# A change to a kernel

A Trainium2 kernel in raw Bass. Each change is traced through the code before it is run; then its result is given, and at the end why.

## The inputs

The reference program's inputs, by name, type and shape:

~~~text
x: float32 [3125, 256]
src: int32 [53125]
dst: int32 [53125]
edge_attr_3: float32 [53125, 3]
L0_gnn_W: float32 [256, 256]
L0_gnn_a_src: float32 [8, 32]
L0_gnn_a_dst: float32 [8, 32]
L0_gnn_edge_W: float32 [256, 3]
L0_gnn_edge_b: float32 [256]
L0_gnn_bias: float32 [256]
L1_gnn_W1l: float32 [256, 256]
L1_gnn_b1l: float32 [256]
L1_gnn_W1r: float32 [256, 256]
L1_gnn_W2l: float32 [256, 256]
L1_gnn_b2l: float32 [256]
L1_gnn_W2r: float32 [256, 256]
L1_gnn_W3l: float32 [256, 256]
L1_gnn_b3l: float32 [256]
L1_gnn_W3r: float32 [256, 256]
L2_gnn_W: float32 [256, 256]
L2_gnn_b: float32 [256]
L3_gnn_W0: float32 [256, 256]
L3_gnn_al0: float32 [4, 64]
L3_gnn_ar0: float32 [4, 64]
L3_gnn_b0: float32 [256]
L3_gnn_W1: float32 [256, 256]
L3_gnn_al1: float32 [4, 64]
L3_gnn_ar1: float32 [4, 64]
L3_gnn_b1: float32 [256]
~~~

## The kernel

This version passes the check below. Parts that the changes do not touch are left out, as marked.

~~~python
import concourse.bass as bass
from concourse import mybir
from contextlib import ExitStack
F32 = mybir.dt.float32
I32 = mybir.dt.int32
BF16 = mybir.dt.bfloat16
F16 = mybir.dt.float16
ALU = mybir.AluOpType
ACT = mybir.ActivationFunctionType
AX = mybir.AxisListType
N, E, D = 3125, 53125, 256
P = 128
FC = D // P
TILES = -(-E // P)
TILES += -TILES % 32
PAD_E = TILES * P
NPAD = -(-N // (5 * P)) * 5 * P
CW = 4 * P
CHUNKS = [(0, P)] + [(lo, CW) for lo in range(P, NPAD, CW)]
NCH = len(CHUNKS)
# ... lines 21 to 25 left out
TW = D + 16
T = 8
NG = TILES // T
SLOTS = T + 1
LAYERS = [("gat_edge", 8, D + 16), ("sum", 0, D), ("sum", 0, D), ("sum", 0, D), ("sum", 0, D),
          ("gat", 4, D + 8), ("gat", 4, D + 8)]
NL = len(LAYERS)
ATT = [l for l in range(NL) if LAYERS[l][0] != "sum"]
# ... lines 34 to 52 left out
TABLES_ASIDE = 16 * 4
ASIDE = 16 * 3 * 4
SUM_BUFS = 4
PENS = 3 * P + 1
TQ = TILES // 4
PARTS = 3
LANDED_BEFORE = {l: 16 * T * NG // SUM_BUFS * ATT.index(l) for l in ATT}
PACK = 4
PACKS = TILES // PACK
SPAN = 36
KEYS = ROWS * SPAN
CP = 14
NCK = -(-PACKS // CP)
CC = CP * SPAN
HQ = 5
NQ = ROWS // HQ
PACKS_OF = [min(CP, PACKS - c * CP) for c in range(NCK)]
PIECE = HQ * CC // 2
# ... lines 71 to 76 stand in the diff
    return isinstance(g, int) and g == NG - 1
def gnn_program(nc, a, out, stop):
    last_stage = NL - 1 if stop is None else stop
    ctx = ExitStack()
    with ctx:
        def sb(name, shape, dt=F32):
            return ctx.enter_context(nc.sbuf_tensor(name, shape, dt))
        def sem(name):
            return ctx.enter_context(nc.semaphore(name))
        xT = sb("xT", [P, FC, NPAD])
        rT = sb("rT", [P, FC, NPAD])
        acc = sb("acc", [P, FC, WIDE])
        den = sb("den", [9, WIDE])
        inv = sb("inv", [9, 2, CW])
        std = sb("std", [P, 2, 8])
        floor = sb("floor", [9, 1])
        norm = sb("norm", [P, NPAD])
        w_table = [sb(f"w_table{s}", [P, FC, TW if s in (0, 5, 6) else D]) for s in range(NL)]
# ... lines 95 to 97 left out
        w_enc = sb("w_enc", [4 * PARTS * PARTS, D], BF16)
# ... lines 99 to 109 left out
        src_idx = sb("src_idx", [P, TILES], I32)
        dst_idx = sb("dst_idx", [P, TILES], I32)
        base = sb("base", [P, NG], I32)
        last = sb("last", [1, NG], I32)
        windows = sb("windows", [1, NG], I32)
        local = sb("local", [P, TILES])
# ... lines 116 to 118 left out
        off = sb("off", [P, TILES])
        in_row = sb("in_row", [P, TILES])
        lo_of = sb("lo_of", [P, TILES], F16)
        iota16 = sb("iota16", [P, KEYS], F16)
        more_upto = sb("more_upto", [P, PACKS])
        more_before = sb("more_before", [P, PACKS])
        more_total = sb("more_total", [P, 1], I32)
        more_at = sb("more_at", [P, 16])
        rows = sb("rows", [P, 4 * T * TW])
        spread = sb("spread", [P, ROWS * P])
        attr_all = spread[:, 0:2 * T * P]
        high_rows = spread[:, 2 * T * P:3 * T * P].bitcast(BF16)
        high_row = high_rows.rearrange("p (h e) -> p h e", h=2)
        near = sb("near", [P, 2, T, 4 * PARTS], BF16)
        split = sb("split", [P, 2, 4, 4 * PARTS], BF16)
        left = sb("left", [P, 2, 4, 4])
        gat_pen_row = sb("gat_pen_row", [1, SEGS * 2 * 4 * SLOTS])
        edge_pen_row = sb("edge_pen_row", [1, 4 * 8 * SLOTS])
        perm = sb("perm", [33, 2, 4, SLOTS])
        edge_perm = sb("edge_perm", [65, 2, 8, SLOTS])
        tile_base = sb("tile_base", [1, TILES], I32)
        edge_turned = attr_all.rearrange("p (b t e) -> p b t e", b=2, t=T)
        low = rT[:, :, :].rearrange("p f n -> p (f n)")
# ... lines 142 to 150 stand in the diff
        w_edge_rest = early[0:4, 4608:4608 + D]
        w_edge_part = early[0:4, 4608 + D:4608 + D + PARTS * D // 2].bitcast(BF16).rearrange("p (k n) -> p k n", k=PARTS)
        turned_hot = attr_all[:, 0:T * P].bitcast(BF16).rearrange("p (b t e) -> p b t e", b=2, t=T)
        gat_hot = [attr_all[:, T * P:2 * T * P].rearrange("p (t n) -> p t n", t=T),
                   w_roots[:, 0:T * P].rearrange("p (t n) -> p t n", t=T)]
        gat_sums = w_roots[:, T * P:T * P + 2 * (D + 4)].rearrange("p (b d) -> p b d", b=2)
        near_all = norm[:, 0:TILES * 2 * PARTS].bitcast(BF16).rearrange("p (t w) -> p t w", t=TILES)
        near_of_tile = rows[0:TQ, 2 * T * TW:2 * T * TW + 2 * P * 4 * PARTS].bitcast(BF16).rearrange("p (j w) -> p j w", j=4)
        xp = [low[:, k * ROWS * P:(k + 1) * ROWS * P].bitcast(BF16).rearrange("p (t d) -> p t d", t=ROWS) for k in range(2)]
        xp.append(spread[:, :].bitcast(BF16).rearrange("p (t d) -> p t d", t=ROWS))
        ring = [rows[:, q * PIECE:(q + 1) * PIECE].bitcast(F16).rearrange("p (h c) -> p h c", h=HQ) for q in range(NQ)]
        adj_stage = [x[:, 0:ROWS * CC // 2].bitcast(F16).rearrange("p (h c) -> p h c", h=ROWS) for x in (low, early)]
        key_hot = [norm[:, k * KEYS // 2:(k + 1) * KEYS // 2].bitcast(F16) for k in range(KEY_BUFS - 1)]
        key_hot.append(spread[:, 2 * T * P:2 * T * P + KEYS // 2].bitcast(F16))
        src_tile = spread[:, 2560:2560 + TILES].bitcast(I32)
        key = spread[:, 2560:2560 + TILES]
        whole = spread[:, 2560 + TILES:2560 + TILES + PACKS].bitcast(I32)
        lo_hot = [spread[:, b * LO_TILES * P // 2:(b + 1) * LO_TILES * P // 2].bitcast(F16).rearrange("p (t n) -> p t n", t=LO_TILES)
# ... lines 169 to 194 left out
        def tb(w, b):
            at = 4 * FC * CW + CW + b * 4 * w
            return rows[:, at:at + 4 * w].rearrange("p (k w) -> p k w", k=4)
        dst_by_group = rT[0:NG, 0, 0:T * P].bitcast(I32)
        in_tile = rT[0:NG, 0, T * P:T * P + T * P // 2].bitcast(BF16)
        first_of_tile = rT[0:NG, 0, 2 * T * P + 16:2 * T * P + 24].bitcast(I32)
# ... lines 201 to 203 left out
        ps = ctx.enter_context(nc.psum_tensor("ps", [P, 8, 512], F32))
        h_ps = ps[:, 0:2, 0:TW]
# ... lines 206 to 218 left out
        gat_ex_ps = [ps[:, 1, b * 4 * T:(b + 1) * 4 * T].rearrange("p (t h) -> p t h", t=T) for b in range(2)]
        gat_max_ps = ps[0:32, 1, 128:256]
        gat_ps = [ps[:, 2 + b, 0:D] for b in range(2)]
        gat_den_ps = [ps[0:4, 2 + b, D:D + P] for b in range(2)]
        edge_den_ps = [ps[0:9, 2 + b, D:D + P] for b in range(2)]
        gat_node_ps = [ps[:, 6 + b, 0:D + 4] for b in range(2)]
        edge_node_ps = [ps[:, 6 + b, 0:TW] for b in range(2)]
        tables = {l: nc.dram_tensor(f"table{l}", (NPAD, LAYERS[l][2]), F32, kind="Internal").ap() for l in ATT}
        scores = {l: nc.dram_tensor(f"scores{l}", (NPAD, 4 * PARTS), BF16, kind="Internal").ap() for l in (5, 6)}
        in_tiles = nc.dram_tensor("in_tiles", (NG, T * P), BF16, kind="Internal").ap()
        attr_parts = nc.dram_tensor("attr_parts", (4 * PARTS * PARTS, PAD_E), BF16, kind="Internal").ap()
        w_edge_parts = nc.dram_tensor("w_edge_parts", (PARTS, 4, D), BF16, kind="Internal").ap()
        pen_ends = nc.dram_tensor("pen_ends", (2, TILES), F32, kind="Internal").ap()
        adjacency = nc.dram_tensor("adjacency", (NCK * NQ * P, HQ * CC), F16, kind="Internal").ap()
        inverse_degrees = nc.dram_tensor("inverse_degrees", (1, NPAD), F32, kind="Internal").ap()
        pen_rows = nc.dram_tensor("pen_rows", (TILES, PENS), F32, kind="Internal").ap()
        loaded = sem("loaded")
# ... lines 236 to 246 stand in the diff
        seg_landed = [sem("seg_landed0"), sem("seg_landed1")]
        gat_seg_landed = [sem(f"gat_seg_landed{j}") for j in range(SEGS)]
        seg_free = sem("seg_free")
        tables_ready = sem("tables_ready")
        aside = sem("aside")
        tables_aside = sem("tables_aside")
        indices_loaded = sem("indices_loaded")
        acc_cleared = sem("acc_cleared")
        attr_split = sem("attr_split")
        turned_hot_ready = sem("turned_hot_ready")
        er_ready = sem("er_ready")
        msg_ready = sem("msg_ready")
        split_step = sem("split_step")
        split_ready = sem("split_ready")
        near_gathered = sem("near_gathered")
        near_turned = sem("near_turned")
        near_held = sem("near_held")
        near_copied = sem("near_copied")
        enc_ready = sem("enc_ready")
        enc_copied = sem("enc_copied")
# ... lines 267 to 315 left out
        key_used = sem("key_used")
# ... lines 317 to 328 left out
        class Steps:
# ... lines 330 to 341 left out
            def wait(self, at):
                self.eng.wait_ge(self.s, at)
# ... lines 344 to 349 left out
        def wait_alone(eng, s, value):
            eng.wait_ge(s, value)
            eng.sem_inc(passed, 1)
        def pair_loop(eng, step):
            for par in range(2):
                step(par, 0, par)
            with eng.Fori(1, NG // 2 - 1) as i:
                for par in range(2):
                    step(2 * i + par, i, par)
            for par in range(2):
                step(NG - 2 + par, NG // 2 - 1, par)
        class Turns:
# ... lines 362 to 364 left out
            def now(self):
                return self.eng.snap(self.reg, min_val=0, max_val=NL * (NG + PACKS + N // P + 1))
# ... lines 367 to 379 left out
        def tables_stored(eng, c):
            if c >= 0 and c // NCH in SUMS:
                eng.wait_ge(parts_ready, c - NCH + 1)
            elif c >= 0:
                eng.wait_ge(stored[c % 2], STORES[c + 1][c % 2])
        def layer_done(eng, l):
            if l in ATT:
                eng.wait_ge(added, NG * (ATT.index(l) + 1) + 1)
                eng.wait_ge(windows_done, NG * (ATT.index(l) + 1))
            else:
                eng.wait_ge(layer_added, l)
        def store_tables(sp, s):
            last = s == last_stage
            for i, (lo, n) in enumerate(CHUNKS):
# ... lines 394 to 396 left out
                to = out if last else tables[s + 1]
# ... lines 398 to 405 left out
        def src_rows(l, par):
            W = LAYERS[l][2]
            at = par * T * TW
            return rows[:, at:at + T * W].rearrange("p (t w) -> p t w", t=T)
# ... lines 410 to 415 left out
        def gat_loop(eng, step, chain=None, per=0):
            def alone(g):
                step(g, g // SUM_BUFS, g % SUM_BUFS)
                if chain:
                    chain.flat()
            for g in range(SUM_BUFS):
                alone(g)
            body = 2 * SUM_BUFS
            with eng.Fori(0, NG // body - 1) as i:
                if chain:
                    chain.enter(i, 2 * per)
                for j in range(body):
                    step(body * i + SUM_BUFS + j, 2 * i + 1 + j // SUM_BUFS, j % SUM_BUFS)
                if chain:
                    chain.leave(NG // body - 1)
            for g in range(NG - body, NG):
                alone(g)
        def tables_landed(eng, l, par, h):
            if l == 0:
                eng.wait_ge(seg_landed[par], SEG_LOADS[l] * (h + 1))
            else:
                eng.wait_ge(gat_seg_landed[par], SEG_LOADS[l] * (NG // SEGS * (l - 5) + h + 1))
        def next_group(j, h, ahead):
            return (j + ahead) % SUM_BUFS, h + (j + ahead) // SUM_BUFS
        def pair_of(j, h):
            return j % 2, 2 * h + j // 2
        def edge_pe(pe, l, turns, sum_turns):
            mm = nc.tensor.matmul
            H = 8
            TH = T * H
            HS = H * SLOTS
            pe.wait_ge(row_out, ROWS * (l + 1))
            pe.wait_ge(tables_aside, TABLES_ASIDE)
            pe.wait_ge(aside, ASIDE + 16)
            def encode(m, j, h, q):
                par, turn = pair_of(j, h)
                if q == 0:
                    pe.wait_ge(attr_landed[par], 16 * (turn + 1))
                if not (q == 0 and isinstance(m, int) and m == 0):
                    pe.wait_ge(enc_copied, 4 * m + q)
                for i in range(2):
                    k = 2 * q + i
# ... lines 458 to 463 stand in the diff
                pe.wait_ge(span_landed[q], 32 * (m + 1))
                if not (q == 0 and isinstance(m, int) and m == 0):
                    pe.wait_ge(prod_ready, 4 * m + q)
                for i in range(2):
                    k = 2 * q + i
                    ins = mm(ps[:, i, 0:TW], edge_turned[:, par, k, :], spans[:, k, :], start=True, stop=True)
                ins.then_inc(h_ready, 1)
            def turn_scores(n):
                if not (isinstance(n, int) and n == 0):
                    pe.wait_ge(resc_copied, n)
                wait_alone(pe, al_ready, n + 1)
                nc.tensor.transpose(alT_ps[0:TH, :], al3[:, 0:TH], ident[:, :]).then_inc(alT_ready, 1)
            def edges(n):
                wait_alone(pe, scans_ready, n + 1)
                for j, ends in ((0, fwd[0:TH + 1, P - 1:P]), (1, bwd[0:TH + 1, 0:1])):
                    ins = mm(edge_ps[:, j * HS:(j + 1) * HS], ends, edge_perm[:, j, :, :].rearrange("p h s -> p (h s)"),
                             start=True, stop=True)
# ... lines 481 to 494 left out
            def sum_tiles(par, b, ks):
                for k in ks:
                    ins = mm(edge_node_ps[par], edge_hot[par][:, k, :], src_rows(l, b)[:, k, 0:TW],
# ... lines 498 to 522 left out
            def step(g, h, j):
                n = None if is_last(g) else g + 1
                m = None if n is None or is_last(n) else n + 1
                of_m = (m, *next_group(j, h, 2))
# ... lines 527 to 569 left out
        def adjacency_pe(pe):
            mm = nc.tensor.matmul
            pe.wait_ge(row_out, ROWS)
            for j in range(PACKS):
                if j >= 4:
                    pe.wait_ge(adj_copied, 2 * (j - 3))
                for k in range(PACK):
# ... lines 577 to 581 left out
                    for h, (at, end) in enumerate(HALVES):
                        ins = mm(adj_ps[j % 4][:, h, 0:(end - at) * SPAN], lo, hot[:, at * SPAN:end * SPAN],
                                 start=k == 0, stop=k == PACK - 1)
                    ins.then_inc(key_used, 1)
            pe.wait_ge(adj_copied, 2 * PACKS)
        def sum_pe(pe, l, turns, sum_turns):
            mm = nc.tensor.matmul
            pe.wait_ge(row_out, ROWS * (l + 1))
            for c in range(NCK):
# ... lines 591 to 593 left out
                for q in range(NQ):
# ... lines 595 to 597 left out
                    for i in range(HQ):
                        t = HQ * q + i
                        for f in range(FC):
                            for k in range(PARTS):
                                ins = mm(chunk_ps[c % 2][:, f, 0:width], xp[k][:, t, f * P:(f + 1) * P], ring[q][:, i, 0:width],
                                         start=t == 0 and k == 0, stop=t == ROWS - 1 and k == PARTS - 1)
                    ins.then_inc(piece_used, 1)
            def window(w):
                pe.wait_ge(more_ready, turns.now() + 1)
                for k in range(PACK):
                    for h, (at, end) in enumerate(HALVES):
                        ins = mm(more_adj_ps[:, h, 0:(end - at) * SPAN], more_lo_hot[:, k, :], more_key_hot[:, k, at * SPAN:end * SPAN],
# ... lines 610 to 613 left out
                for t in range(ROWS):
                    for f in range(FC):
                        for k in range(PARTS):
                            ins = mm(more_ps[:, f, :], xp[k][:, t, f * P:(f + 1) * P], of_tile[:, t, :],
                                     start=t == 0 and k == 0, stop=t == ROWS - 1 and k == PARTS - 1)
# ... lines 619 to 622 left out
        def gat_pe(pe, l, turns, sum_turns):
# ... lines 624 to 626 left out
            ag, gl = NG * ATT.index(l), NG * (l - 5)
            pe.wait_ge(row_out, ROWS * (l + 1))
            def spread_scores(n, j, h):
# ... lines 630 to 632 left out
                for k in range(T):
                    for part in range(PARTS):
                        ins = mm(er_ps[:, k * H:(k + 1) * H], turned_hot[:, par, k, :],
                                 near[:, par, k, part * H:(part + 1) * H], start=part == 0, stop=part == PARTS - 1)
# ... lines 637 to 688 left out
            def step(g, h, j):
# ... lines 690 to 693 left out
                if n is not None:
                    edges(n)
                    if not is_last(n):
                        spread_scores(n + 1, *next_group(j, h, 2))
# ... lines 698 to 707 left out
            for j in range(4):
                if j > 1:
                    pe.wait_ge(near_held, 4 * (l - 5) + j - 1)
                for w in range(4 * PARTS):
                    ins = mm(near_ps[j % 2][:, w // 4, w % 4, :], near_of_tile[:, j, :].rearrange("p (n w) -> p n w", w=4 * PARTS)[:, :, w],
# ... lines 713 to 723 left out
        def node_pe(pe, s):
# ... lines 725 to 740 left out
            def factors(i):
# ... lines 742 to 746 left out
                elif i > 0:
# ... lines 748 to 828 left out
        def edge_act(act, l):
# ... lines 830 to 846 left out
            def encoded(m, q):
                at = 4 * m + q
                act.wait_ge(enc_ready, at + 1)
                if not (isinstance(at, int) and at < 2):
                    act.wait_ge(prod_ready, at - 1)
                nc.scalar.activation(enc[:, q % 2, :, :].rearrange("p t (h d) -> p t h d", h=H)[:, :, :, 1:HEAD],
                                     enc_ps.rearrange("p t (h d) -> p t h d", h=H), ACT.Relu).then_inc(enc_copied, 1)
# ... lines 854 to 863 left out
            def node_sums_out(g, j):
                act.wait_ge(node_ready, g + 1)
                nc.scalar.activation(edge_sums[:, j % 2, 0:D].rearrange("p (h d) -> p h d", h=H),
                                     edge_node_ps[j % 2][:, H:TW].rearrange("p (h d) -> p h d", h=H)[:, :, 1:HEAD], ACT.Copy)
                nc.scalar.activation(edge_sums[:, j % 2, D:D + 9], edge_node_ps[j % 2][:, 0:9], ACT.Copy).then_inc(node_copied, 1)
            def step(g, h, j):
                n = None if is_last(g) else g + 1
                m = None if n is None or is_last(n) else n + 1
                b = (j + 1) % SUM_BUFS
# ... lines 873 to 888 left out
            nc.scalar.activation(enc.rearrange("p b t (h d) -> p (b t h) d", h=H)[:, :, 0:1], unit[:, :].unsqueeze(2).broadcast_to([P, 4 * H, 1]), ACT.Copy)
# ... lines 890 to 898 left out
        def gat_act(act, l):
            H = 4
            TH = T * H
            ag, gl = NG * ATT.index(l), NG * (l - 5)
# ... lines 903 to 921 left out
            def step(g, h, j):
# ... lines 923 to 928 left out
                if not is_last(g):
                    weights(g + 1, (j + 1) % SUM_BUFS)
# ... lines 931 to 940 left out
        def adjacency_act(act):
            act.wait_ge(tables_aside, TABLES_ASIDE)
            for j in range(PACKS):
# ... lines 944 to 948 left out
                act.wait_ge(key_used, PACK * (j + 1))
# ... lines 950 to 953 left out
        def node_act(act, s):
# ... lines 955 to 969 left out
            def middle(i):
# ... lines 971 to 974 left out
                if s == 3:
                    ins = nc.scalar.activation(norm[:, lo:lo + n], norm[:, lo:lo + n], ACT.Sqrt)
# ... lines 977 to 1013 left out
                    middle(x + 1)
                    if x >= 2:
                        rows_out(x - 2, 1)
            else:
                for i in range(NCH):
                    roots_out(i)
                    rows_out(i, 0)
                    middle(i + 1)
                    rows_out(i, 1)
        def edge_dve(dve, l, ch, turns, sum_turns):
            V = nc.vector
            H = 8
            TH = T * H
            HS = H * SLOTS
            node_reg = dve.alloc_register(f"node{l}")
            grid = lambda x: x[:, 0:TH].rearrange("p (t h) -> p t h", h=H)
            def turned_hots(x, j, h):
                par, turn = pair_of(j, h)
# ... lines 1032 to 1042 stand in the diff
                dve.wait_ge(prod_ready, 4 * m + q + 1)
                V.tensor_reduce(grid(al)[:, 2 * q:2 * q + 2, :], prod[:, q % 2, :, :].rearrange("p t (h d) -> p t h d", h=H),
                                AX.X, ALU.add).then_inc(reduced, 1)
            def edge_scores(n, b, h):
                dve.wait_ge(reduced, 4 * n + 4)
                rows_landed(dve, l, b, h)
                ch.then(V.tensor_tensor(grid(al), grid(al), src_rows(l, b)[:, :, 0:H], ALU.add))
                V.scalar_tensor_tensor(al3[:, 0:TH], al[:, 0:TH], 0.2, al[:, 0:TH], ALU.mult, ALU.max).then_inc(al_ready, 1)
            def scans(n, j, h):
                par, turn = pair_of(j, h)
                tables_landed(dve, l, par, turn)
                dve.wait_ge(alT_ready, n + 1)
                aT, pn = alT_ps[0:TH, :], pens[0:TH, par, 0:P + 1]
                V.tensor_tensor_scan(fwd[0:TH, :], pn[:, 0:P], aT, -BIG, ALU.add, ALU.max)
                V.tensor_tensor_scan(bwd[0:TH, ::-1], pn[:, 1:P + 1][:, ::-1], aT[:, ::-1], -BIG, ALU.add,
                                     ALU.max).then_inc(scans_ready, 1)
            def carry(n, par):
                dve.wait_ge(last_ready, n + 1)
# ... lines 1061 to 1080 left out
            def messages(g, b, half):
# ... lines 1082 to 1084 left out
                z = x[:, :, H:TW].rearrange("p t (h d) -> p t h d", h=H)[:, :, :, 1:HEAD]
                V.tensor_tensor(z, z, x[:, :, 0:H].unsqueeze(3).broadcast_to([P, 4, H, D // H]), ALU.mult).then_inc(msg_ready, 1)
            def rescale_node(g, par):
# ... lines 1088 to 1093 left out
                V.tensor_tensor(col, col, resc_f[par][:, :].unsqueeze(2), ALU.mult)
                dcol = den[0:H, bass.ds(node, 1)]
                V.tensor_tensor(dcol, dcol, resc_h[par][0:H, :], ALU.mult).then_inc(rescaled, 1)
# ... lines 1097 to 1101 left out
            def add_group(g, par):
# ... lines 1103 to 1107 left out
                def window(w):
# ... lines 1109 to 1115 left out
                    V.tensor_copy(edge_sums[:, par, 0:D].rearrange("p (h d) -> p h d", h=H),
                                  edge_node_ps[par][:, H:TW].rearrange("p (h d) -> p h d", h=H)[:, :, 1:HEAD])
# ... lines 1118 to 1126 left out
            def step(g, h, j):
                n = None if is_last(g) else g + 1
                m = None if n is None or is_last(n) else n + 1
                of_n, of_x = next_group(j, h, 1), next_group(j, h, 3)
# ... lines 1131 to 1135 left out
                if m is not None:
                    products(m, 0)
                if n is not None:
                    edge_scores(n, *of_n)
                messages(g, j, 1)
                if m is not None:
                    reductions(m, 0)
                if n is not None:
                    scans(n, *of_n)
                if m is not None:
                    products(m, 1)
                if n is not None:
                    carry(n, of_n[0] % 2)
                if m is not None:
                    reductions(m, 1)
                    products(m, 2)
                if n is not None:
                    maxima(n, of_n[0] % 2)
                if m is not None:
# ... lines 1155 to 1161 stand in the diff
            V.memset(bwd[TH:TH + 1, :], 1.0)
            ch.then(V.memset(edge_row, 0.0))
            ch.then(V.memset(edge_row[:, 0, :, 0:1], -BIG))
# ... lines 1165 to 1171 stand in the diff
            products(1, 0)
            edge_scores(0, 0, 0)
            reductions(1, 0)
            scans(0, 0, 0)
            products(1, 1)
            carry(0, 0)
            reductions(1, 1)
# ... lines 1179 to 1185 stand in the diff
            add_group(NG - 1, 1)
        def adjacency_dve(dve):
            V = nc.vector
            def lo_hots(b):
                if b > 1:
                    dve.wait_ge(key_used, LO_TILES * (b - 1))
                V.tensor_tensor(lo_hot[b % 2], iota16[:, 0:P].unsqueeze(1).broadcast_to([P, LO_TILES, P]),
                                lo_of[:, b * LO_TILES:(b + 1) * LO_TILES].unsqueeze(2).broadcast_to([P, LO_TILES, P]),
                                ALU.is_equal).then_inc(lo_made, 1)
            lo_hots(0)
            for t in range(TILES):
                if t % LO_TILES == LO_TILES // 2 and t // LO_TILES + 1 < TILES // LO_TILES:
                    lo_hots(t // LO_TILES + 1)
                if t >= KEY_BUFS:
                    dve.wait_ge(key_used, t - KEY_BUFS + 1)
                V.tensor_scalar(key_hot[t % KEY_BUFS], iota16[:, :], key[:, t:t + 1], None, ALU.is_equal).then_inc(key_made, 1)
        def sum_dve(dve, l, turns, sum_turns, more_turns):
# ... lines 1203 to 1212 left out
            def weigh(j, node):
# ... lines 1214 to 1216 left out
                V.tensor_tensor(weighed[j % 3], sums(j), norm[:, bass.ds(node, SPAN)].unsqueeze(1).broadcast_to([P, FC, SPAN]),
                                ALU.mult).then_inc(window_weighed, 1)
# ... lines 1219 to 1237 left out
            def window(w):
# ... lines 1239 to 1250 left out
                turn, back, keys = more_at[:, 2:3], more_at[:, 3:4], more_at[:, 4:8]
                early_by, late_by = more_at[:, 8:12], more_at[:, 12:16]
                then(V.tensor_tensor(turn, of_w, more_before[:, bass.ds(j, 1)], ALU.subtract))
                then(V.tensor_scalar(back, turn, -float(SPAN), None, ALU.mult))
                then(V.tensor_scalar(keys, off[:, bass.ds(j * PACK, PACK)], back, None, ALU.add))
                V.tensor_scalar(early_by, keys, 0.0, 4.0 * KEYS, ALU.is_lt, ALU.mult)
                then(V.tensor_scalar(late_by, keys, float(SPAN), float(KEYS), ALU.is_ge, ALU.mult))
# ... lines 1258 to 1260 left out
                then(V.scalar_tensor_tensor(at_of, turn, float(SPAN), pack[:, bass.ds(j, 1)], ALU.mult, ALU.add))
# ... lines 1262 to 1265 left out
                at = V.value_load(at_of[0:1, :], min_val=0, max_val=N)
# ... lines 1267 to 1272 left out
                win = acc[:, :, bass.ds(at, SPAN)]
                if mean:
                    then(V.tensor_tensor(weighed[0], more_ps, norm[:, bass.ds(at, SPAN)].unsqueeze(1).broadcast_to([P, FC, SPAN]), ALU.mult))
# ... lines 1276 to 1284 left out
        def gat_dve(dve, l, ch, turns, sum_turns):
# ... lines 1286 to 1289 left out
            ag, gl = NG * ATT.index(l), NG * (l - 5)
# ... lines 1291 to 1296 left out
            def edge_scores(n, b, h):
# ... lines 1298 to 1300 left out
                V.scalar_tensor_tensor(al3[:, 0:TH], al[:, 0:TH], 0.2, al[:, 0:TH], ALU.mult, ALU.max).then_inc(al_ready, 1)
# ... lines 1302 to 1318 left out
            def maxima(n, at):
# ... lines 1320 to 1322 left out
                for j, into in ((0, gat_max_ps), (1, segmax[0:TH, :])):
                    ch.then(V.scalar_tensor_tensor(into, gat_pens[at][0:TH, P + 1 + j * P:2 * P + 1 + j * P],
# ... lines 1325 to 1329 left out
            def messages(g, b, half):
# ... lines 1331 to 1333 left out
                V.tensor_tensor(x[:, :, 0:D].rearrange("p t (h d) -> p t h d", h=H), x[:, :, 0:D].rearrange("p t (h d) -> p t h d", h=H),
                                gat_ex_ps[b % 2][:, 4 * half:4 * half + 4, :].unsqueeze(3).broadcast_to([P, 4, H, D // H]), ALU.mult).then_inc(msg_ready, 1)
            def rescale_node(g, par):
# ... lines 1337 to 1340 left out
                V.tensor_tensor(col, col, gat_resc_ps.unsqueeze(2), ALU.mult)
                dcol = den[0:H, bass.ds(node, 1)]
                V.tensor_tensor(dcol, dcol, resc_h[par][0:H, :], ALU.mult).then_inc(rescaled, 1)
# ... lines 1344 to 1371 left out
            def step(g, h, j):
                n = None if is_last(g) else g + 1
                b, hn = next_group(j, h, 1)
# ... lines 1375 to 1379 left out
                if n is not None:
                    scans(n, b)
                    if not is_last(n):
                        turned_hots(n + 1, *next_group(j, h, 2))
# ... lines 1384 to 1403 left out
            add_group(NG - 1, 1)
        def node_dve(dve, s, ch):
# ... lines 1406 to 1409 left out
            rows_of = slice(0, 9 if s == 0 else LAYERS[s][1])
# ... lines 1411 to 1416 left out
            def reciprocals(i):
# ... lines 1418 to 1420 left out
                x = inv[rows_of, i % 2, 0:n]
                if s == 0 and i > 1:
                    dve.wait_ge(deg_held[i % 2], 16 * (i // 2))
                ch.then(V.tensor_scalar(x, den[rows_of, lo:lo + n], floor[rows_of, :] if s == 0 else 1e-30, None, ALU.max))
                V.reciprocal(x, x).then_inc(inv_ready, 1)
            def inputs(i):
# ... lines 1427 to 1434 left out
                if s in ATT:
                    ch.then(V.tensor_tensor(x, acc[:, :, lo:lo + n], ps[:, 0:FC, 0:n], ALU.mult))
# ... lines 1437 to 1444 left out
                elif s == 3:
                    V.tensor_scalar(norm[:, lo:lo + n], ps[:, 0, 0:n], 1.0, None, ALU.add).then_inc(to_act, 1)
                    V.tensor_tensor(x, acc[:, :, lo:lo + n], xT[:, :, lo:lo + n], ALU.add).then_inc(v_ready, 1)
                else:
                    V.tensor_tensor(x, acc[:, :, lo:lo + n], both(norm[:, lo:lo + n]), ALU.mult).then_inc(to_act, 1)
# ... lines 1450 to 1466 left out
            def diagonals(i):
# ... lines 1468 to 1471 left out
                V.scalar_tensor_tensor(diag[:, 0:n].rearrange("p (k n) -> p k n", k=nk),
                                       ident[:, :].unsqueeze(1).broadcast_to([P, nk, P]), float(D),
                                       std[:, i % 2, 4:4 + nk].unsqueeze(2).broadcast_to([P, nk, P]),
                                       ALU.mult, ALU.mult).then_inc(diag_ready, 1)
            def normed(i):
# ... lines 1477 to 1479 left out
                ins = V.tensor_tensor(x, u[i % 2][:, :, 0:n], both(ps[:, 2, 0:n]), ALU.mult)
                if s == 3 and not last:
# ... lines 1482 to 1484 left out
                    ins = V.tensor_tensor(scaled[i % 2][:, :, 0:n], x, both(norm[:, lo:lo + n]), ALU.mult)
                ins.then_inc(st_ready, 1)
            def inverse_root(i):
                if s == 3:
                    lo, n = CHUNKS[i]
                    dve.wait_ge(from_act, fb + i + 1)
                    ch.then(V.reciprocal(norm[:, lo:lo + n], norm[:, lo:lo + n]))
# ... lines 1492 to 1509 left out
            elif s == 5:
# ... lines 1511 to 1527 left out
        def _(sp):
# ... lines 1529 to 1534 left out
            for n, s in enumerate((0, 5, 6)):
                sp.dma_start(part[n][:, :, 0:D], a[f"w_out{s}"].rearrange("(k p) i -> p k i", p=P)).then_inc(score_loaded[min(n, 1)], 16)
                sp.dma_start(part[n][:, 0, D:D + 4], a[f"score_cols{s}"]).then_inc(score_loaded[min(n, 1)], 16)
                if s == 0:
                    for k in range(FC):
                        sp.dma_start(w_table[0][:, k, 8:TW].rearrange("p (h d) -> p h d", h=8)[:, :, 1:HEAD],
# ... lines 1541 to 1544 left out
            load_index(dst_idx[:, :], a["dst_idx"])
# ... lines 1546 to 1566 left out
            for k in range(PARTS):
                for j in range(PARTS):
                    at = 4 * (PARTS * k + j)
                    sp.dma_start(attr_parts[at:at + 4, :].rearrange("c (b n) -> (c b) n", n=ATTR), attr_part[:, k, :]).then_inc(aside, 16)
# ... lines 1571 to 1573 left out
            sp.dma_start(w_enc[:, :], w_edge_parts.rearrange("k c d -> (k c) d").unsqueeze(0).broadcast_to([PARTS, PARTS * 4, D])
# ... lines 1575 to 1581 left out
            def inverses_out():
# ... lines 1583 to 1587 left out
                sp.dma_start(norm[:, :], inverse_degrees[0:1, :].partition_broadcast(P)).then_inc(norm_loaded, 16)
            def load_adjacency(l):
                for c in range(NCK):
                    for q in range(NQ):
                        at = NQ * c + q
                        if c > 0:
                            sp.wait_ge(piece_used, NQ * NCK * (l - 1) + at - NQ + 1)
                        elif q < 3:
                            sp.wait_ge(row_ready, ROWS * (l + 1))
                        else:
                            sp.wait_ge(parts_ready, NCH * l)
                        made, to = adjacency[at * P:(at + 1) * P, :], ring[q].rearrange("p h c -> p (h c)")
                        if PACKS_OF[c] < CP:
                            made = made.rearrange("p (h c) -> p h c", h=HQ)[:, :, 0:PACKS_OF[c] * SPAN]
                            to = ring[q][:, :, 0:PACKS_OF[c] * SPAN]
                        sp.dma_start(to, made).then_inc(piece_landed[q], 16)
            def high_of(x, par):
                sp.dma_start(high_row[:, par, :], in_tiles[bass.ds(x, 1), :].partition_broadcast(P)).then_inc(high_landed[par], 16)
            def edge_tables(x, h, par):
                early = isinstance(x, int) and x < 2
                if isinstance(x, int) and x == 0:
                    high_of(0, 0)
                    high_of(1, 1)
                elif not is_last(x):
                    sp.wait_ge(edge_turned_ready, x)
                    high_of(x + 1, 1 - par)
                if not early:
                    sp.wait_ge(enc_ready, 4 * x - 4)
# ... lines 1616 to 1624 stand in the diff
                sp.wait_ge(seg_free, x + 1)
                sp.dma_start(pens[0:T * 8, par, :], pen_rows[bass.ds(x * T, T), :].unsqueeze(1).broadcast_to([T, 8, PENS])
                             ).then_inc(seg_landed[par], 16)
                for j in range(2):
                    at = (2 * par + j) * 8 * SLOTS
                    sp.dma_start(edge_pen_row[0:1, at:at + 8 * SLOTS].rearrange("o (h s) -> o h s", h=8)[:, :, 1 - j:SLOTS - j],
                                 pen_ends[j:j + 1, bass.ds(x * T, T)].unsqueeze(1).broadcast_to([1, 8, T])
                                 ).then_inc(seg_landed[par], 16)
            for l in ATT:
                if l >= n_edge_layers:
                    break
                kind, H, _ = LAYERS[l]
                def seg(g, j, l=l, H=H):
                    done = NG * ATT.index(l) + 2
                    sp.wait_ge(seg_free, done if isinstance(g, int) else done - SEGS + g + 1)
                    sp.dma_start(gat_high[j], in_tiles[bass.ds(g, 1), :].partition_broadcast(P)).then_inc(gat_seg_landed[j], 16)
                    sp.dma_start(gat_pens[j][0:T * H, :],
                                 pen_rows[bass.ds(g * T, T), :].unsqueeze(1).broadcast_to([T, H, PENS])).then_inc(gat_seg_landed[j], 16)
                    for k in range(2):
                        at = (2 * j + k) * H * SLOTS
                        sp.dma_start(gat_pen_row[0:1, at:at + H * SLOTS].rearrange("o (h s) -> o h s", h=H)[:, :, 1 - k:SLOTS - k],
# ... lines 1646 to 1655 left out
                else:
# ... lines 1657 to 1661 left out
                    with sp.Fori(1, NG // SEGS) as i:
# ... lines 1663 to 1667 left out
        def _(pool):
# ... lines 1669 to 1676 left out
            def band(x, pattern, base, mult, width, base2=None):
                one_left.then(nc.gpsimd.memset(x, 1.0))
                one_left.then(nc.gpsimd.affine_select(out=x, in_=x, compare_op=ALU.is_ge, fill=0.0,
                                                      base=base, pattern=pattern, channel_multiplier=mult))
                one_left.then(nc.gpsimd.affine_select(out=x, in_=x, compare_op=ALU.is_ge, fill=0.0, base=width - 1 - base,
                                                      pattern=[[-s, n] for s, n in pattern], channel_multiplier=-mult))
# ... lines 1683 to 1691 left out
            for rest, part_of in ((attr_rest, attr_part), (w_edge_rest, w_edge_part)):
                for k in range(PARTS):
                    splitting.then(nc.gpsimd.tensor_copy(part_of[:, k, :], rest))
                    if k < PARTS - 1:
                        splitting.then(nc.gpsimd.tensor_tensor(rest, rest, part_of[:, k, :], ALU.subtract))
            pool.sem_inc(attr_split, 1)
            def split_rows(l):
                for i, (lo, n) in enumerate(CHUNKS):
                    nk, b, at = n // P, (NCH * l + i) % 2, lo // P
                    wait_alone(pool, row_out, ROWS * l + at + nk)
                    x = tb(D, b)[:, 0:nk, :]
                    to = [xp[k][:, at:at + nk, :] for k in range(PARTS)]
# ... lines 1704 to 1713 left out
                    splitting.then(nc.gpsimd.tensor_copy(to[:, :, 0:4], er))
                    splitting.then(nc.gpsimd.tensor_tensor(rest[:, 0, :, :], er, to[:, :, 0:4], ALU.subtract))
                    splitting.then(nc.gpsimd.tensor_copy(to[:, :, 4:8], rest[:, 0, :, :]))
                    splitting.then(nc.gpsimd.tensor_tensor(rest[:, 1, :, :], rest[:, 0, :, :], to[:, :, 4:8], ALU.subtract))
                    nc.gpsimd.tensor_copy(to[:, :, 8:12], rest[:, 1, :, :]).then_inc(split_ready, 1)
            for l in range(n_edge_layers):
                kind = LAYERS[l][0]
                if kind == "sum":
                    split_rows(l)
                    continue
                ag = NG * ATT.index(l)
                if kind == "gat":
                    split_scores(l)
                for c in (NCH * (l + 1) - 2, NCH * (l + 1) - 1):
                    tables_stored(pool, c)
                if kind == "gat":
                    for j in range(4):
# ... lines 1731 to 1736 stand in the diff
                        wait_alone(pool, near_turned, 4 * (l - 4))
                    if l == 0 and g == SUM_BUFS:
                        wait_alone(pool, adj_stored[1], ADJ_STORED)
                        nc.gpsimd.memset(acc[:, :, :], 0.0).then_inc(acc_cleared, 1)
                    if g >= SUM_BUFS:
                        wait_alone(pool, rows_free, ag + g - SUM_BUFS + 1)
                    for k in range(T):
                        if kind == "gat" and g > 0 and k == T // 2:
                            wait_alone(pool, er_ready, NG * (l - 5) + g)
                        pool.indirect_dma_start(
                            src_rows(l, par)[:, k, :], None, tables[l][:, :],
                            bass.IndirectOffsetOnAxis(ap=src_idx[:, g * T + k:g * T + k + 1], axis=0)
# ... lines 1749 to 1754 stand in the diff
            pe.wait_ge(consts, CONSTS)
            def score_weights(n, cols, m):
                for k in range(FC):
                    ins = mm(ps[:, m, 0:cols] if n == 0 else ps[:, 1 + n, m * cols:(m + 1) * cols],
                             part[n][:, k, m * P:(m + 1) * P], st[:, k, n * 16:n * 16 + cols], start=k == 0, stop=k == 1)
                return ins
            pe.wait_ge(score_loaded[0], 64)
            pe.wait_ge(built, 1)
            for m in range(FC):
                ins = score_weights(0, 16, m)
            ins.then_inc(built_pe, 1)
            pe.wait_ge(score_loaded[1], 64)
            pe.wait_ge(built, 2)
            for n in (1, 2):
                for m in range(FC):
                    ins = score_weights(n, 8, m)
            ins.then_inc(built_pe, 1)
# ... lines 1772 to 1781 left out
        def _(act):
# ... lines 1783 to 1786 left out
            for l in range(n_edge_layers):
                if LAYERS[l][0] == "gat_edge":
                    edge_act(act, l)
                elif LAYERS[l][0] == "gat":
# ... lines 1791 to 1793 left out
        def _(dve):
# ... lines 1795 to 1803 left out
            def score_columns(n, H):
                for j in range(2):
                    for k in range(FC):
                        ins = V.tensor_scalar(st[:, k, 16 * n + j * H:16 * n + (j + 1) * H], head_col[H][:, k, :],
                                              part[n][:, 0, D + 2 * j + k:D + 2 * j + k + 1], None, ALU.mult)
# ... lines 1809 to 1815 left out
            for m in range(FC):
                V.tensor_copy(w_table[0][:, m, 0:8], ps[:, m, 0:8])
                ins = V.tensor_copy(w_table[0][:, m, 8:TW].rearrange("p (h d) -> p h d", h=8)[:, :, 0:1], ps[:, m, 8:16].unsqueeze(2))
# ... lines 1819 to 1822 left out
            V.tensor_tensor(by_group(local), by_group(dst_idx), base[:, :].unsqueeze(2).broadcast_to([P, NG, T]), ALU.subtract)
# ... lines 1824 to 1829 left out
            V.scalar_tensor_tensor(lo_of[:, :], src_tile, -float(P), src_idx[:, :], ALU.mult, ALU.add)
            ch.then(V.tensor_tensor(by_pack(off), by_pack(dst_idx), pack[:, :].unsqueeze(2).broadcast_to([P, PACKS, PACK]), ALU.subtract))
            ch.then(V.scalar_tensor_tensor(in_row[:, :], src_tile, float(SPAN), off[:, :], ALU.mult, ALU.add))
            ch.then(V.tensor_scalar(key[:, :], off[:, :], float(SPAN), float(KEYS), ALU.is_ge, ALU.mult))
# ... lines 1834 to 1836 left out
            ch.then(V.tensor_scalar(whole, more_upto[:, :], 1.0 / SPAN, None, ALU.mult))
            ch.then(V.tensor_copy(more_before[:, :], whole))
            ch.then(V.scalar_tensor_tensor(more_upto[:, :], more_before[:, :], -float(SPAN), more_upto[:, :], ALU.mult, ALU.add))
# ... lines 1840 to 1847 left out
            V.tensor_tensor(of_tile(in_tile), of_tile(dst_by_group), first_of_tile.unsqueeze(2).broadcast_to([NG, T, P]), ALU.subtract)
            V.tensor_scalar(tile_at[:, :].unsqueeze(2), seg_of_tile[:, :, 1:2], NPAD - P, 4 * PARTS, ALU.min, ALU.mult)
            V.tensor_scalar(tile_base[:, :], dst_idx[0:1, :], NPAD - P, None, ALU.min)
            for at, x, y in ((0, slice(1, P + 2), slice(0, P + 1)), (P + 1, slice(1, P + 1), slice(0, 1)),
                             (2 * P + 1, slice(1, P + 1), slice(P + 1, P + 2))):
                a, b = seg_of_tile[:, :, x], seg_of_tile[:, :, y]
                ins = V.tensor_tensor(pens_of_tile[:, :, at:at + a.shape[2]], a, b.broadcast_to(list(a.shape)), ALU.not_equal)
# ... lines 1855 to 1862 left out
            V.tensor_scalar(ends_of_tile, ends_of_tile, -BIG, None, ALU.mult)
            ch.then(V.tensor_scalar(pens_of_tile, pens_of_tile, -BIG, None, ALU.mult))
# ... lines 1865 to 1878 left out
            for l in range(n_edge_layers):
# ... lines 1880 to 1882 left out
                elif LAYERS[l][0] == "gat":
# ... lines 1884 to 1889 left out
INS = (["xT", "src_idx", "dst_idx", "base_row", "biases", "w_edge", "attrT"] + [f"w_table{s}" for s in range(NL)]
       + ["w_root1", "w_root2", "w_root3"] + [f"{n}{s}" for s in (0, 5, 6) for n in ("w_out", "score_cols")]
       + ["dst_groups", "dst_seg", "last_row", "pack_row", "last_pack_row"])
def lay_out(x, src, dst, edge_attr_3, **w):
# ... lines 1894 to 1900 left out
    o["src_idx"] = src_p.reshape(TILES, P).T
    o["dst_idx"] = dst_p[1:-1].reshape(TILES, P).T
# ... lines 1903 to 1906 left out
    o["dst_groups"] = dst_p[1:-1].reshape(NG, T * P)
    seg = np.stack([dst_p[t * P:t * P + P + 2] for t in range(TILES)])
    o["dst_seg"] = seg
    attr = np.asarray(edge_attr_3)
    o["attrT"] = np.zeros((4, PAD_E), attr.dtype)
    o["attrT"][:3, :E] = attr.T
# ... lines 1913 to 1943 left out
~~~

## The check

Each version is built for the chip and then run in the instruction-level simulator with its race detector on. The run must end, and the outputs must be finite and agree with the reference within bounds. A version can fail by a data race, a semaphore race, a deadlock, NaN or inf, wrong values, a read of memory that it has not written, or a refusal by the build. The simulator fills memory that was never written with NaN and refuses most reads of bytes that still belong to an earlier tile.

## Change 1, to the kernel above

~~~diff
--- before.py
+++ after.py
@@ -71,6 +71,7 @@
 HALVES = ((0, 13), (13, ROWS))
 KEY_BUFS = 8
 LO_TILES = 16
+SPREAD = 3
 ADJ_STORED = 16 * NCK // 2
 MORE_STEPS = 11
 def is_last(g):
@@ -142,9 +143,10 @@
         edge_hot = [low[:, b * T * P:(b + 1) * T * P].rearrange("p (t n) -> p t n", t=T) for b in range(2)]
         edge_sums = low[:, 2 * T * P:2 * T * P + 2 * (9 + D)].rearrange("p (b d) -> p b d", b=2)
         spans = low[:, 2592:2592 + T * TW].rearrange("p (t w) -> p t w", t=T)
+        target = norm[:, 2080:2080 + 4 * TW].rearrange("p (b t w) -> p b t w", b=2, t=2)
         enc = low[:, 4768:4768 + 4 * 8 * HEAD].rearrange("p (b t d) -> p b t d", b=2, t=2)
         prod = norm[:, 0:4 * 8 * HEAD].rearrange("p (b t d) -> p b t d", b=2, t=2)
-        attr = norm[0:4 * PARTS * PARTS, 1280:1280 + T * P].bitcast(BF16).rearrange("p (b e) -> p b e", b=2)
+        attr = norm[0:4 * PARTS * PARTS, 1056:1056 + T * P].bitcast(BF16).rearrange("p (b e) -> p b e", b=2)
         early = acc[:, :, :].rearrange("p f n -> p (f n)")
         attr_rest = early[:, 0:ATTR]
         attr_part = early[:, ATTR:ATTR + PARTS * ATTR // 2].bitcast(BF16).rearrange("p (k n) -> p k n", k=PARTS)
@@ -236,11 +238,12 @@
         consts = sem("consts")
         built = sem("built")
         src_landed = [sem(f"src_landed{b}") for b in range(SUM_BUFS)]
-        span_landed = [sem(f"span_landed{q}") for q in range(4)]
+        span_landed = [sem(f"span_landed{q}") for q in range(SPREAD)]
         high_landed = [sem("high_landed0"), sem("high_landed1")]
         attr_landed = [sem("attr_landed0"), sem("attr_landed1")]
         edge_turned_ready = sem("edge_turned_ready")
         h_ready = sem("h_ready")
+        target_landed = [sem("target_landed0"), sem("target_landed1")]
         prod_ready = sem("prod_ready")
         reduced = sem("reduced")
         rows_free = sem("rows_free")
@@ -458,6 +461,8 @@
                     ins = mm(enc_ps[:, i, :], attr[:, par, k * P:(k + 1) * P], w_enc[:, :], start=True, stop=True)
                 ins.then_inc(enc_ready, 1)
             def spread(m, j, h, q):
+                if q >= SPREAD:
+                    return
                 par, turn = pair_of(j, h)
                 if q == 0:
                     pe.wait_ge(edge_turned_ready, m + 1)
@@ -1032,11 +1037,16 @@
                 dve.wait_ge(high_landed[par], 16 * (turn + 1))
                 V.tensor_scalar(edge_turned[:, par, :, :].rearrange("p t e -> p (t e)"), high_row[:, par, :], rank[:, 0:1],
                                 None, ALU.is_equal).then_inc(edge_turned_ready, 1)
-            def products(m, q):
-                at = 4 * m + q
-                dve.wait_ge(enc_copied, at + 1)
-                dve.wait_ge(h_ready, at + 1)
-                V.tensor_tensor(prod[:, q % 2, :, :], enc[:, q % 2, :, :], h_ps[:, :, H:TW], ALU.mult).then_inc(prod_ready, 1)
+            def products(m, q, j=None, h=None):
+                dve.wait_ge(enc_copied, 4 * m + q + 1)
+                if q < SPREAD:
+                    dve.wait_ge(h_ready, SPREAD * m + q + 1)
+                    rows_of = h_ps[:, :, H:TW]
+                else:
+                    par, turn = pair_of(j, h)
+                    dve.wait_ge(target_landed[par], 32 * (turn + 1))
+                    rows_of = target[:, par, :, H:TW]
+                V.tensor_tensor(prod[:, q % 2, :, :], enc[:, q % 2, :, :], rows_of, ALU.mult).then_inc(prod_ready, 1)
             def reductions(m, q):
                 if q == 0 and not (isinstance(m, int) and m == 0):
                     dve.wait_ge(al_ready, m)
@@ -1155,7 +1165,7 @@
                     reductions(m, 2)
                 rescale_node(g, j % 2)
                 if m is not None:
-                    products(m, 3)
+                    products(m, 3, *next_group(j, h, 2))
                     reductions(m, 3)
             edge_row = edge_perm[TH:TH + 1, :, :, :]
             V.memset(fwd[TH:TH + 1, :], 1.0)
@@ -1165,7 +1175,7 @@
             ch.then(V.memset(edge_row[:, 1, :, T:SLOTS], -BIG))
             turned_hots(0, 0, 0)
             for q in range(4):
-                products(0, q)
+                products(0, q, 0, 0)
                 reductions(0, q)
             turned_hots(1, 1, 0)
             turned_hots(2, 2, 0)
@@ -1179,7 +1189,7 @@
             products(1, 2)
             maxima(0, 0)
             reductions(1, 2)
-            products(1, 3)
+            products(1, 3, 1, 0)
             reductions(1, 3)
             ch.flat()
             gat_loop(dve, step, ch, EDGE_STEPS)
@@ -1616,9 +1626,9 @@
                 sp.dma_start(attr[:, par, :], attr_parts[:, bass.ds(x * T * P, T * P)]).then_inc(attr_landed[par], 16)
                 if early and x == 0:
                     sp.wait_ge(adj_stored[0], ADJ_STORED)
-                for q in range(4):
+                for q in range(SPREAD):
                     if not (early and x == 0):
-                        sp.wait_ge(h_ready, 4 * x + q - 3)
+                        sp.wait_ge(h_ready, SPREAD * (x - 1) + q + 1)
                     for k in (2 * q, 2 * q + 1):
                         node = sp.value_load(tile_base[0:1, bass.ds(x * T + k, 1)], min_val=0, max_val=NPAD - P)
                         sp.dma_start(spans[:, k, :], tables[0][bass.ds(node, P), :]).then_inc(span_landed[q], 16)
@@ -1731,6 +1741,14 @@
                         pool.indirect_dma_start(
                             near_of_tile[:, j, :], None, scores[l].rearrange("n (w o) -> (n w) o", o=1),
                             bass.IndirectOffsetOnAxis(ap=tile_at[:, j:j + 1], axis=0)).then_inc(near_gathered, 16)
+                def target_rows(g):
+                    if g >= 2:
+                        wait_alone(pool, prod_ready, 4 * (g - 2) + 4)
+                    for k in range(2):
+                        at = g * T + 2 * SPREAD + k
+                        pool.indirect_dma_start(
+                            target[:, g % 2, k, :], None, tables[0][:, :],
+                            bass.IndirectOffsetOnAxis(ap=dst_idx[:, at:at + 1], axis=0)).then_inc(target_landed[g % 2], 16)
                 for g in range(NG):
                     par = g % SUM_BUFS
                     if kind == "gat" and g == 2:
@@ -1749,6 +1767,10 @@
                             ).then_inc(src_landed[par], 16)
                         if rests(kind, g, k):
                             wait_alone(pool, src_landed[par], LANDED_BEFORE[l] + g // SUM_BUFS * 16 * T + 16 * (k + 1))
+                    if l == 0 and g > 0:
+                        target_rows(g - 1)
+                if l == 0:
+                    target_rows(NG - 1)
         @block.tensor
         def _(pe):
             mm = nc.tensor.matmul
~~~

### Trace

1. The diff, hunk by hunk.
- `SPREAD = 3` is new.
- `target = norm[:, 2080:2080 + 4 * TW]` is new; `attr` moves within `norm` from column 1280 to 1056, partitions 0:36.
- `span_landed` shrinks from 4 semaphores to 3; `target_landed` gets two.
- PE `spread` returns for q = 3.
- DVE `products` takes j and h, and for q = 3 reads `target` in SBUF instead of `h_ps`; its h_ready count becomes `SPREAD * m + q + 1`.
- Three call sites pass j and h.
- SP loads `spans` only for q < 3, with new h_ready values.
- Pool gets `target_rows(g)`: two indirect DMAs of table 0 into `target[:, g % 2]`, called after the gathers of group g + 1 and once at the end.

2. Sizes. E = 53125 gives TILES = 416 and NG = 52. NPAD = 3200, so ROWS = 25 (25 tiles of 128) and KEYS = 25 * 36 = 900. TW = 272, and HEAD must be 33 (8 + 8 * 33 = 272). `prod` covers `norm` 0:1056, `attr` 1056:2080, `target` 2080:3168, inside 3200. The three do not overlap one another, and `norm` itself is unchanged in size.

3. h_ready counts. PE increments it three times per group m. The DVE for m = 0, q = 2 waits for 3; m = 1, q = 0 waits for 4; m = 51, q = 2 waits for 156 = 3 * 52. SP for x = 1, q = 0 waits for 1, meaning the matmuls on `spans` tiles 0 and 1 of group 0 are done; x = 51, q = 2 waits for 153. These match.

4. Is a PSUM overwrite opened by skipping q = 3? PE for m = 1, q = 0 still waits for `prod_ready, 4 * m + q` = 4, so products(0, 3) is past, and for q = 1 it waits for 5. The earlier read of `h_ps` is products(0, 2), number 3. Closed by that wait.

5. Operands of products for q = 3: `enc[:, 1]` is SBUF fp32 [P, 2, 264] and `target[:, par, :, 8:272]` has the same shape. Two SBUF inputs both start at partition 0. Legal on VectorE.

6. target_landed parity. `target_rows(g)` increments `g % 2` by 2 * 16 = 32. pair_of for group m gives par = m % 2 and turn = m // 2: next_group(3, 0, 2) is (1, 1), giving par 1, turn 2, and m = 5. The wait is 32 * 3 = 96, after groups 1, 3 and 5. The group 5 gather waits for prod_ready 4 * 3 + 4 = 16, the end of group 3, whose products waited for the full 64. So only one group per parity is in flight, and its two DMAs are both awaited. No ambiguous count.

7. Could Pool deadlock? `target_rows(2)`, at g = 3, waits for prod_ready 4. Group 0 products need target group 0 (issued at g = 1), spans, attr and the adjacency phase, none of which needs Pool's g = 4 on the printed lines. `target_rows(3)` at g = 4 waits for 8, given by the prologue products(1, 3), whose edge_scores(0) needs source group 0, already issued. For a middle trip, g = 20: its gathers need rows_free 17, and `target_rows(19)` waits for 72, which is products(17, 3) in step 15. Both are behind Pool's own progress. The final `target_rows(51)` waits for 200 = 4 * 50, products(49, 3) in step 47. No cycle appears. Lines on acc_cleared waits are left out.

8. Indices: `dst_idx[:, at]` with at = 8g + 6 + k, at most 415. The padded destination values are set in left-out lines, so whether they stay under NPAD is open.

9. Who else uses `norm` 2080:3168? `key_hot = [norm[:, k * KEYS // 2:(k + 1) * KEYS // 2] ... for k in range(KEY_BUFS - 1)]`: seven buffers of 450 columns, 0:3150. Buffers 4 (1800:2250), 5 (2250:2700) and 6 (2700:3150) overlap `target`. DVE writes them in `adjacency_dve` at `V.tensor_scalar(key_hot[t % KEY_BUFS], ...)` for t up to 415, and PE reads them as `hot` until key_used is complete.

10. Does adjacency finish before the first target gather? `adjacency_pe` starts with `pe.wait_ge(row_out, ROWS)`, after table 0's rows are out. Pool at l = 0 waits through `tables_stored(pool, 5)` and `(pool, 6)` on the storing of those same rows. So both start at about the same time. Pool then issues g = 0's eight gathers, g = 1's eight, and `target_rows(0)`. For g < 2 that function has no wait. `target_rows(1)` follows g = 2's gathers, also with no wait.

11. Is there a later guard in time? Pool's only adjacency wait is `if l == 0 and g == SUM_BUFS: wait_alone(pool, adj_stored[1], ADJ_STORED)`, at g = 4, guarding the memset of `acc`. The waits possible under `rests` are on src_landed, which says nothing about key_used. `target_rows(2)`, at g = 3, is covered because prod_ready 4 implies DVE is past adjacency; groups 0 and 1 are not.

12. Do `attr` and `spans` share this hole? SP waits for adj_stored[0] before the spans. The first `attr` load precedes that wait, and its guard would have to stand in SP lines left out. That says nothing for Pool, whose queue is separate. The source rows gathered at g < 4 go to `rows`, which the printed adjacency buffers do not touch, so those gathers needed no guard.

13. Timing. Adjacency makes 416 key_hots of 900 elements with packs of matmuls behind them. Pool needs 16 gathers and then writes `norm` 2080:2624. The Trainium skill's DMA page says that only the completion semaphore gives order, and DVE waits for target_landed only in products(0, 3), after its adjacency writes. So the gather's write is unordered with DVE writes and PE reads of key_hot[4] and key_hot[5]; `target_rows(1)` hits 2624:3168, in key_hot[5] and key_hot[6].

14. Ranking. The unguarded `target_rows(0)` write over key_hot is unordered on every schedule and would be met during adjacency. Wrong adjacency counts or overwritten target rows would follow, but the race detector should report the access first. Padding indices remain unseen. The forecast is a data race in `norm`.

Verdict before the run: it fails with a data race (chance of passing: 6 in 100).

### Result

The version failed with a data race.

~~~text
RaceCondition: Single-core race (core 0)
WRITE(norm) without proper synchronization with prior op READ(norm) which is PE instruction #88, but this WRITE is only synchronized with PE instructions through #62. The current op is SDMA packets on SWDGE queue 0 (qPoolDynamic) engines 0,1,2,3,4,5,6,7,8,9,10,11,12,13,14,15 (#16 on engine 0).
Prior Instruction I-6810 :  PE Matmult out=[dt.float32@ps_set+3584:[[4096, 128], [1, 432]]] in=[dt.float16@norm_set+4068:[[6400, 128], [1, 432]], dt.float16@spread_set+1536:[[6400, 128], [1, 128]]] start_tensor_calc=True stop_tensor_calc=False tile_size=(128, 128) tile_position=(0, 0)  update:S[key_used]++1
Current Instruction I-1628 :  PL DMACopy out=[dt.float32@norm_set+2080:[[3200, 128], [1, 272]]] in=[dt.float32@table0_set:[[272, 3200], [1, 272]], dt.int32@dst_idx_set+6:[[416, 128], [1, 1]], R[Pool_last_index_1626]] queue=qPoolDynamic mode=Copy oob_is_err=True cce_op=AluOpType.bypass single_packet=False ant_dge_precooked=False  update:S[target_landed0]+=16
~~~

## Trying a fix

Steps 9 to 11 found it: I-1628, `target_rows(0)` writing `norm` from 2080, meets PE #88, I-6810, reading `key_hot[4]` (4068 in fp16); Pool is synchronized only through #62. A repair needs all 416 `key_used` increments before the first target gather, covering `target_rows(1)` too.

~~~diff
--- before.py
+++ after.py
@@ -1743,4 +1743,6 @@
                             bass.IndirectOffsetOnAxis(ap=tile_at[:, j:j + 1], axis=0)).then_inc(near_gathered, 16)
                 def target_rows(g):
+                    if g == 0:
+                        wait_alone(pool, key_used, TILES)
                     if g >= 2:
                         wait_alone(pool, prod_ready, 4 * (g - 2) + 4)
~~~

`key_used` rises once per tile, so `TILES` proves every PE read of the key buffers, and the DVE writes before them, finished; Pool's order then covers both unguarded target gathers. Adjacency needs nothing from groups 2 and 3 on the printed lines, so no cycle should arise. Remaining risks are padded indices, the extra gathers' descriptor space, and left-out waits on `h_ready` or users of `norm`. These weigh less than the closed race. Chance of passing: 82 in 100.

The patched version passed the check.

The run confirms that the message is gone and no second fault showed; the patched version was not run on a chip. The patch cures the fault: both unguarded target writes now follow the last adjacency read. It gives up an overlap, since the gathers of groups 2 and 3 queue behind the wait. The try asks for all 416 increments, which is one more than the fault needs: the last reads of `key_hot[4]`, `key_hot[5]` and `key_hot[6]` are those of tiles 412, 413 and 414, and tile 415 uses the eighth buffer, in `spread`. Another guard is likely `adj_stored[1]`, already awaited at `g == SUM_BUFS`, though its stores stand in left-out lines.

## Why change 1 failed

The rule is that a buffer placed over columns that an earlier phase uses under another name needs its first write ordered after that phase's last read or write of those columns. Before change 1 `norm` held no `target`: Pool's early gathers went only to `rows`, so its adjacency wait could stand as late as `g == SUM_BUFS`.

A chip would be exposed as well: the architecture overview of the Trainium skill says that the engines run in parallel and synchronize only through semaphores, and no semaphore wait covers this pair. Overwritten one-hot keys or target rows are the likely damage (not run).

The trace in hindsight. The forecast was right. Steps 9 to 11 decided it, and step 13 named the buffer in the message. Recounted: 156 and 153 for `h_ready`, 72 and 200 for `prod_ready`, 96 for `target_landed`, and 2080:2624 for the first `target` half all hold. Step 11's cover for `target_rows(2)` assumes the order of the DVE phases, which is in left-out lines; steps 7, 8 and 12 also rest partly on such lines. The patched version keeps the `target_landed` counts, the padded indices and the operands of products(m, 3), so those doubts are settled for the simulator only.

To carry over. When a change places a new buffer in memory that an earlier phase uses under another name, list every alias of those columns and check that the new writer's first trips are ordered after the last use, by a wait on its own queue or through a chain of other waits, since a reuse wait that starts at `g >= 2` leaves those trips open.
